# A change to a kernel

A Trainium2 kernel in raw Bass. Each change is traced through the code before it is run; then its result is given, and at the end why.

## The inputs

The reference program's inputs, by name, type and shape:

~~~text
x: float32 [8, 512, 256]
ctx_1024: float32 [8, 512, 256]
mask_Bx1xSxS2_ik1: int32 [8, 1, 512, 512]
L0_attn_ln_w: float32 [256]
L0_attn_ln_b: float32 [256]
L0_attn_in_proj_w: float32 [1288, 256]
L0_attn_conv_w: float32 [768, 4]
L0_attn_conv_b: float32 [768]
L0_attn_dt_bias: float32 [8]
L0_attn_A_log: float32 [8]
L0_attn_D: float32 [8]
L0_attn_norm_w: float32 [512]
L0_attn_out_proj_w: float32 [256, 512]
L0_xattn_adj: float32 [512, 512]
L0_xattn_Wq: float32 [256, 256]
L0_xattn_bq: float32 [256]
L0_xattn_Wk: float32 [256, 256]
L0_xattn_bk: float32 [256]
L0_xattn_Wv: float32 [256, 256]
L0_xattn_bv: float32 [256]
L0_xattn_Wo: float32 [256, 256]
L0_xattn_bo: float32 [256]
L0_ffn_tile_sigs: float32 [8, 32]
L0_ffn_W: float32 [8, 256, 256]
L0_ffn_b: float32 [8, 256]
~~~

## The kernel

This version passes the check below. Parts that the changes do not touch are left out, as marked.

~~~python
from contextlib import ExitStack
import numpy as np
import concourse.bass as bass
# ... lines 4 to 9 stand in the diff
ACT = mybir.ActivationFunctionType
AX = mybir.AxisListType
P = 128
B, S, E = 8, 512, 256
C = S // P
KE = E // P
# ... lines 16 to 18 left out
AH, AD = 16, 16
HG = 4
G = AH // HG
VW = 17
# ... lines 23 to 30 stand in the diff
OUT = AH + LAG
EVAC_DVE = (1, 5, 7, 11, 15)
NT = 8
# ... lines 34 to 36 left out
SEG = 32
SEGS = S // SEG + NT
BLOCKS = SEGS * SEG // P
PAIRS = BLOCKS * B // 2
ROW = B * E
# ... lines 42 to 45 left out
SUMMED = [max(i for i, (kk, n) in enumerate(PAIR) if kk == k) + 1 for k in range(BLOCKS)]
# ... lines 47 to 49 left out
STATS_AT = [(g, (2 * n, 2 * n + 1)) for g in range(STATS_IN, AHEAD) for n in range(B // 2)] + [(None, None)] * 10 + [(AHEAD, range(AHEAD))] + [
# ... lines 51 to 54 left out
RT = dict(slot=P, first=NT, seg_at=S // SEG, seg=SEGS, before=NT * NT, block_at=BLOCKS - 1, blk=BLOCKS, blk_slot=BLOCKS, pos1=C)
CONV_ORDER = (4, 5, 0, 1, 2, 3)
ROUTE_B = B - 2
# ... lines 58 to 166 left out
def schedule():
    when = {e: [[] for _ in range(SLOTS)] for e in ("sp", "pe", "act", "dve", "pool")}
    for e in when:
        todo = []
        for b in range(B):
            for stage, where in STAGES.items():
# ... lines 173 to 180 left out
                if e in where:
                    todo.append((where[e] + TICKS * UNITS * b, b, stage))
# ... lines 183 to 187 left out
S_BANKS = 3
# ... lines 189 to 199 left out
def build(nc, t):
    ctx = ExitStack()
    with ctx:
        def sb(name, shape, dt=F32):
# ... lines 204 to 211 stand in the diff
        triu = sb("triu", [P, P])
        stril = sb("stril", [P, P], F32R)
        ones = sb("ones", [P, P])
        nhalf = sb("nhalf", [P, 8])
        proj = sb("proj", [P, KE * CT * P + KE * DI + PRE * (DC - 1 + S)])
# ... lines 217 to 219 left out
        wout = sb("wout", [P, KI, E])
        wq, wk, wv, wo = (sb(n, [P, KE, E]) for n in ("wq", "wk", "wv", "wo"))
# ... lines 222 to 227 left out
        bq, bk = sb("bq", [P, KE]), sb("bk", [P, KE])
        bvb, bob = sb("bvb", [P, E]), sb("bob", [P, E])
        xio = sb("xio", [P, 2, C * E])
# ... lines 231 to 233 left out
        xnr = sb("xnr", [P, 2, C, E])
        xn, xr = xnr[:, 0, :, :], xnr[:, 1, :, :]
        x1, xq = sb("x1", [P, C, E]), xr
        xnT = sb("xnT", [P, KE, S])
        pre = proj[:, KE * CT * P + KE * DI:].rearrange("p (n s) -> p n s", n=PRE)
        xc = sb("xc", [P, CT, S])
        tsz = sb("tsz", [P, 2 * S + 2 * DI])
        th, sq, zs = tsz[:, 0:2 * S].rearrange("p (n s) -> p n s", n=2), tsz[:, 2 * S:2 * S + DI], tsz[:, 2 * S + DI:]
# ... lines 242 to 254 left out
        tap = ygT
        state = sb("state", [P, NH, HD])
        sdec = state
# ... lines 258 to 270 stand in the diff
        OTs = sb("OTs", [P, S])
        rden = sb("rden", [P, AH])
        On = sb("On", [P, 2, AH, AD])
        OnT = sb("OnT", [P, KE, P])
# ... lines 275 to 283 stand in the diff
            ams[0][:, :, :].rearrange("p c s -> p (c s)"), tsz[:, :], ams[1][:, :, :].rearrange("p c s -> p (c s)"), T[:, :, :].rearrange("p r s -> p (r s)"))]
        b_f = x3[:, :, :, :].rearrange("p o h d -> p (o h d)")[:, 0:BLOCKS * E].rearrange("p (k e) -> p k e", e=E)
        n_f, t_f = zt, xnT
# ... lines 287 to 290 left out
        ps = [ctx.enter_context(nc.psum_tensor(f"ps{i}", [P, 512], F32)) for i in range(S_BANKS)]
        pt = [ctx.enter_context(nc.psum_tensor(f"pt{i}", [P, 512], F32)) for i in range(2)]
        po = ctx.enter_context(nc.psum_tensor("po", [P, 512], F32))
# ... lines 294 to 306 stand in the diff
        sems = {n: sem(n) for n in PER}
        def at(name, b, k):
            return max(b * PER[name] + k, 0)
        def tile(name, b):
            return M_TILES.get((name, b), 0)
        def bank(name, b):
            return pm[tile(name, b) % M_BANKS]
        def full(name, b):
            return m_full[tile(name, b) % M_BANKS]
        def read(name, b):
            return m_read[tile(name, b) % M_BANKS]
# ... lines 318 to 321 left out
        def read_at(name, b):
            return full_at(name, b)
        def free_at(name, b):
            return tile(name, b) // M_BANKS
        step = {n: sem(n) for n in (
            "f_signs", "f_routed", "f_onehot", "f_tables", "f_rows", "f_w", "f_placed", "f_b",
            "f_stats", "f_mean_var", "f_var_eps", "f_rstd", "f_normed", "f_turned", "f_copied", "f_product", "f_sum", "f_biased", "f_x2_late", "f_out")}
        f_in = [sem(f"f_in{k}") for k in range(BLOCKS)]
        f_in_late = [sem(f"f_in_late{k}") for k in range(BLOCKS)]
        route_loads = sem("route_loads")
        rcol, _n = {}, 0
# ... lines 333 to 339 stand in the diff
            return ap[:, :], t[n].rearrange("(k p) -> p k", p=P)
        def matrix(ap, n):
            return ap[:, :, :], t[n].rearrange("(k p) n -> p k n", p=P)
# ... lines 343 to 348 left out
        kv_loads = [(column(bk, "bk"), kv_in), (row(bvb[:, :], "bv"), kv_in)]
        more_loads = [((sq[:, 0:P], t["stril"]), more_consts), (matrix(wz, "wz"), more_consts), (matrix(wout, "wout"), more_consts),
                      (column(nw, "norm_w"), more_consts), (row(dsk[:, :], "D"), more_consts), (matrix(wq, "wq"), more_consts),
                      (column(bq, "bq"), more_consts), (matrix(wo, "wo"), more_consts), (row(bob[:, :], "bo"), more_consts)]
        def total(which):
            return 16 * sum(1 for _, s_ in sp_loads + act_loads + kv_loads + more_loads if s_ is which)
        def unit(u):
            return u // AH, u % AH
        def evac_by(u):
            return "evac_dve" if u % AH in EVAC_DVE else "evac_act"
        def evac_at(u):
            return u // AH * (len(EVAC_DVE) if u % AH in EVAC_DVE else AH - len(EVAC_DVE)) + sum(1 for w in range(u % AH + 1) if (w in EVAC_DVE) == (u % AH in EVAC_DVE))
# ... lines 361 to 364 left out
        def conv_nth(mt, b):
            e = mt not in conv_split(b)[0]
            return sum(len(conv_split(i)[e]) for i in range(b)) + conv_split(b)[e].index(mt)
        def taps_at(mt, b, taps):
            return DC * conv_nth(mt, b) + taps if b >= 0 else 0
        with nc.allow_non_contiguous_dma("vectors of weights, once"), nc.Block() as block:
            @block.sync
            def _(sp):
                def load_x(b):
                    sp.dma_start(x_in[:, :, :], t["x"][b * S:(b + 1) * S, :].rearrange("(c p) e -> p c e", p=P)).then_inc(sems["x_loaded"], 16)
                def load_ctx(b):
                    sp.dma_start(ctx_in[:, :, :], t["ctxT"][b * E:(b + 1) * E, :].rearrange("(k p) s -> p k s", p=P)).then_inc(sems["ctx_loaded"], 16)
# ... lines 377 to 392 stand in the diff
                load_ctx(0)
                for (dst, src), loaded in kv_loads + more_loads:
                    sp.dma_start(dst, src).then_inc(loaded, 16)
                load_mask(0)
                load_mask(1)
                def m(stg, b):
                    k = stg[0]
                    if k == "ln2r" and b + 1 < B:
                        sp.wait_ge(sems["normed"], at("normed", b, C))
# ... lines 402 to 408 stand in the diff
                    if k == "mask" and b >= 2:
                        sp.wait_ge(sems["row_max"], at("row_max", b - 1, 0))
# ... lines 411 to 420 stand in the diff
                        load_ctx(b + 1)
# ... lines 422 to 439 stand in the diff
                        q = stg[1]
                        sp.wait_ge(read(stg, b), read_at(stg, b))
                        if b < LAST:
                            sp.dma_start(x2_early[q * P:(q + 1) * P, b * E:(b + 1) * E], x1[:, q, :]).then_inc(sems[f"x2_out{q % 2}"], 16)
                        else:
                            sp.dma_start(x2_late[q * P:(q + 1) * P, :], x1[:, q, :]).then_inc(step["f_x2_late"], 16)
                    if k == "fw":
                        last = latest([("bc", i) for i in range(CT)] + [("z", c) for c in range(C)], b)
                        sp.wait_ge(full(last, b), full_at(last, b))
                        sp.wait_ge(sems["conv_dve"], DC * sum(len(conv_split(i)[1]) for i in range(B)))
                        sp.wait_ge(sems["conv_pool"], DC * sum(len(conv_split(i)[0]) for i in range(B)))
# ... lines 451 to 456 left out
            def _(pe):
                def mm(out, lhsT, rhs, first, last):
                    return pe.matmul(out, lhsT, rhs, start=first, stop=last)
                def m(stg, b):
# ... lines 461 to 465 left out
                    if b == 0 and k == "cum":
                        pe.wait_ge(consts, total(consts))
                        pe.wait_ge(setup["dve"], 2)
# ... lines 469 to 472 left out
                    if b == 0 and k in ("seg", "x1", "q2"):
                        pe.wait_ge(setup["scaled"], 2 + KI)
# ... lines 475 to 481 left out
                    if k == "dt1":
                        if b == 0:
                            pe.wait_ge(setup["pad"], 1)
                        pe.wait_ge(read(("dtT",), b), free_at(("dtT",), b))
                        for kt in range(KE):
                            pe.wait_ge(read(("lnT", kt), b), read_at(("lnT", kt), b))
# ... lines 488 to 515 left out
                    if k == "k":
                        pe.wait_ge(sems["ctx_loaded"], at("ctx_loaded", b, 16))
                        ct = stg[1]
# ... lines 519 to 585 left out
                        pe.wait_ge(sems["query_normed"], at("query_normed", b, c + 1))
# ... lines 587 to 590 left out
                    if k == "q2":
                        c = stg[1]
                        pe.wait_ge(read(("xqT", c), b), read_at(("xqT", c), b))
# ... lines 594 to 614 left out
                    if k == "r3":
                        pe.wait_ge(step["f_tables"], 1)
                        pe.wait_ge(read(stg, b), free_at(stg, b))
                        for c in range(C):
                            ins = mm(bank(stg, b)[:, 0:BLOCKS], tmp[:, LEFT + c * P:LEFT + (c + 1) * P], tmp[:, RIGHT + c * BLOCKS:RIGHT + (c + 1) * BLOCKS], c == 0, c == C - 1)
# ... lines 620 to 627 left out
                    if k == "op":
                        q = stg[1]
                        pe.wait_ge(read(stg, b), free_at(stg, b))
                        pe.wait_ge(read(("ot", q), b), read_at(("ot", q), b))
                        for kt in range(KE):
                            ins = mm(bank(stg, b)[:, 0:E], OnT[:, kt, :], wo[:, kt, :], kt == 0, kt == KE - 1)
                        ins.then_inc(full(stg, b), 1)
                def score(a, u):
                    qt, h = unit(u)
                    if h == 0:
                        pe.wait_ge(sems[f"q_in{qt % 2}"], at(f"q_in{qt % 2}", a, 16 * 8 * (qt // 2 + 1)))
# ... lines 639 to 647 stand in the diff
                    for kt in range(C):
                        ins = pe.transpose(pt[u % 2][:, kt * P:(kt + 1) * P], T[:, u % RING, kt * P:(kt + 1) * P], ident[:, :])
                    ins.then_inc(sems["turned"], 1)
                def pv(a, n):
                    g = n % G
                    if a == 0 and n == 0:
                        pe.wait_ge(setup["sums"], 1)
                    if n == 0:
                        pe.wait_ge(sems["v_half"], at("v_half", a, 2))
                        for j in range(2):
                            pe.wait_ge(read(("v", j), a), read_at(("v", j), a))
                    for u in range(HG * n, HG * (n + 1)):
                        if u == HG * (n + 1) - 1 or evac_by(u) != evac_by(HG * (n + 1) - 1):
# ... lines 661 to 663 left out
                    for kt in range(C):
                        for hh in range(HG):
                            ins = pe.matmul(po[VT * hh:VT * hh + VW, g * P:(g + 1) * P], vas[a % 2][:, kt, g * HG + hh, :], PT[:, n % 2, hh, kt, :],
                                            start=(kt == 0), stop=(kt == C - 1), tile_position=(0, VT * hh), skip_group_check=True)
                    ins.then_inc(sems["pv"], 1)
                def turn_out(a, qt):
                    pe.wait_ge(sems["sums_out"], at("sums_out", a, qt + 1))
# ... lines 671 to 673 left out
                def pair(i):
                    pe.wait_ge(step["f_normed"], 2 * (i + 1))
                    pe.wait_ge(step["f_copied"], max(0, i - 1))
                    if i < 2:
                        pe.wait_ge(sems[evac_by(UNITS - 2 + i)], at(evac_by(UNITS - 2 + i), LAST, evac_at(UNITS - 2 + i)))
# ... lines 679 to 720 left out
            def _(act):
                for (dst, src), loaded in act_loads:
                    act.dma_start(dst, src).then_inc(loaded, 16)
                def m(stg, b):
# ... lines 725 to 727 left out
                    if b == 0 and k == "bc":
                        act.wait_ge(setup["dve"], 3)
                    if b == 0 and k == "k":
                        act.wait_ge(kv_in, total(kv_in))
                    if b == 0 and k == "q2":
                        act.wait_ge(setup["scaled"], 2 + KI)
                    if k == "lnT":
                        last = latest([("bc", i) for i in range(CT)] + [("z", c) for c in range(C)], b - 1)
                        act.wait_ge(full(last, b - 1), full_at(last, b - 1))
                        for kt in range(KE):
                            act.wait_ge(full(("lnT", kt), b), full_at(("lnT", kt), b))
                            act.activation(xnT[:, kt, :], bank(("lnT", kt), b)[:, :], ACT.Identity, bias=lnb[:, kt:kt + 1], scale=lnw[:, kt:kt + 1]).then_inc(read(("lnT", kt), b), 1)
# ... lines 740 to 745 left out
                    if k == "dt1":
                        act.wait_ge(sems["dt_step"], at("dt_step", b, 2))
                        act.activation(dts[:, 2, :, :], dts[:, 1, :, :], ACT.Exp, scale=-1.0).then_inc(sems["dt_exp"], 1)
                        if b == 0:
                            act.wait_ge(consts, total(consts))
                            act.activation(nega[:, :], alog[:, :], ACT.Exp).then_inc(setup["act"], 1)
                            act.wait_ge(setup["act"], 1)
                            act.mul(nega[:, :], nega[:, :], -1.0).then_inc(setup["act"], 1)
# ... lines 754 to 760 left out
                    if k == "z":
                        act.wait_ge(full(stg, b), full_at(stg, b))
                        if stg[1] == 0:
                            act.wait_ge(sems["k_low"], at("k_low", b, 2))
                        if stg[1] >= 2:
                            act.wait_ge(read(("z", stg[1] - 2), b), read_at(("z", stg[1] - 2), b))
                        act.activation(zt[:, stg[1] % 2, :], bank(stg, b)[:, :], ACT.Tanh, scale=0.5).then_inc(sems["z_tanh"], 1)
                    if k == "cum":
                        act.wait_ge(read(("inter", C - 1), b - 1), read_at(("inter", C - 1), b - 1))
# ... lines 770 to 772 left out
                    if k == "k":
                        act.wait_ge(sems["k_low"], at("k_low", b, 0))
                        for c in (C - 2, C - 1):
# ... lines 776 to 782 stand in the diff
                            act.wait_ge(full(("intra", c - 1), b), full_at(("intra", c - 1), b))
                        else:
# ... lines 785 to 788 left out
                    if k == "gx":
                        c = stg[1]
                        act.wait_ge(full(("xt", c), b), full_at(("xt", c), b))
                        if c:
                            act.wait_ge(read(("intra", c - 1), b), read_at(("intra", c - 1), b))
                        else:
                            act.wait_ge(read(("intra", C - 1), b - 1), read_at(("intra", C - 1), b - 1))
                        act.copy(xt[:, :, :].rearrange("p h d -> p (h d)"), bank(("xt", c), b)[:, :]).then_inc(read(("xt", c), b), 1)
                    if k == "gate":
                        c = stg[1]
                        if b == 0 and c == 0:
                            act.wait_ge(setup["scaled"], 2 + KI)
# ... lines 801 to 817 left out
                            act.wait_ge(full(("q", C - 1), b - 1), full_at(("q", C - 1), b - 1))
                        act.copy(xqT[:, :, :].rearrange("p k i -> p (k i)"), bank(("xqT", c), b)[:, 0:KE * P]).then_inc(read(("xqT", c), b), 1)
                    if k == "q2":
# ... lines 821 to 828 stand in the diff
                    if k == "ot":
                        q = stg[1]
                        act.wait_ge(full(stg, b), full_at(stg, b))
# ... lines 832 to 840 left out
                def evac(a, v):
                    n = v // HG
                    act.wait_ge(sems["turned"], at("turned", a, v + 1))
                    act.wait_ge(sems["pv"], at("pv", a, n - 1))
                    act.copy(PT[:, n % 2, v % HG, :, :].rearrange("p k i -> p (k i)"), pt[v % 2][:, :]).then_inc(sems["evac_act"], 1)
                def take_sums(a, qt):
                    act.wait_ge(sems["pv"], at("pv", a, G * (qt + 1)))
                    act.wait_ge(sems["sums_turned"], at("sums_turned", a, qt))
                    act.copy(OTs[:, :], po[:, :]).then_inc(sems["sums_out"], 1)
                def place(k, j):
                    if j == 0 and k == 0:
                        act.wait_ge(step["f_rows"], 1)
# ... lines 853 to 894 left out
            def route(dve, stg, b):
# ... lines 896 to 911 left out
                if stg[0] == "r1":
# ... lines 913 to 917 left out
                    dve.wait_ge(read(stg, b), read_at(stg, b))
# ... lines 919 to 921 left out
                if stg[0] == "r2":
# ... lines 923 to 927 left out
                    then(dve.tensor_tensor(before, over(segs, [P, NT, NT], 1), rcol["before"].rearrange("p (a b) -> p a b", b=NT), ALU.mult))
# ... lines 929 to 932 left out
                    dve.wait_ge(read(stg, b), read_at(stg, b))
# ... lines 934 to 954 left out
                if stg[0] == "r3":
# ... lines 956 to 958 left out
                    dve.wait_ge(read(stg, b), read_at(stg, b))
                    dve.tensor_copy(row_of[:, :], held).then_inc(step["f_rows"], 1)
            @block.vector
            def _(dve):
                dve.memset(wdt[:, :, NH:], 0.0).then_inc(setup["pad"], 1)
                dve.memset(nhalf[:, :], -0.5).then_inc(setup["dve"], 1)
# ... lines 965 to 973 stand in the diff
                        dve.wait_ge(consts, total(consts))
                        dve.tensor_scalar(cw[:, :, :], cw[:, :, :], 0.5, None, ALU.mult).then_inc(setup["dve"], 1)
                        dve.tensor_scalar(cb[:, :], cb[:, :], 0.5, None, ALU.mult).then_inc(setup["dve"], 1)
                    if k == "prep":
                        dve.wait_ge(more_consts, total(more_consts))
                        dve.tensor_scalar(bq[:, :], bq[:, :], AD ** -0.5, None, ALU.mult).then_inc(setup["scaled"], 1)
                        dve.tensor_copy(stril[:, :], sq[:, 0:P]).then_inc(setup["scaled"], 1)
                        for kt in range(KI):
                            dve.tensor_scalar(wout[:, kt, :], wout[:, kt, :], nw[:, kt:kt + 1], 0.5, ALU.mult, ALU.mult).then_inc(setup["scaled"], 1)
                    if k in ("r1", "r2", "r3"):
# ... lines 984 to 990 stand in the diff
                        dve.wait_ge(setup["act"], 2)
                    if b == 0 and k == "conv":
                        dve.wait_ge(setup["dve"], 5)
# ... lines 994 to 1004 left out
                    if k == "ln2":
# ... lines 1006 to 1008 left out
                        for c in range(C):
                            dve.tensor_scalar(xn[:, c, :], x_in[:, c, :], mv[:, c, 0:1], rs[:, c, 1:2], ALU.subtract, ALU.mult).then_inc(sems["normed"], 1)
                    if k == "ln2r":
                        if b:
                            dve.wait_ge(full(("xqT", C - 1), b - 1), full_at(("xqT", C - 1), b - 1))
                        for c in range(C):
                            dve.tensor_scalar(xr[:, c, :], x_in[:, c, :], mv[:, c, 0:1], rs[:, c, 0:1], ALU.subtract, ALU.mult).then_inc(sems["ln_x"], 1)
                    if k == "dt1":
# ... lines 1017 to 1019 left out
                        dve.wait_ge(read(("dt",), b), read_at(("dt",), b))
# ... lines 1021 to 1073 left out
                                ins.then_inc(sems["v_half"], 1)
# ... lines 1075 to 1079 left out
                        dve.tensor_scalar(ams[b % 2][:, c, :], ams[b % 2][:, c, :].bitcast(I32), 0, MASKED, ALU.is_equal, ALU.mult).then_inc(sems["mask_bias"], 1)
# ... lines 1081 to 1110 left out
                    if k == "intra":
# ... lines 1112 to 1117 left out
                        src = ti if c else xD
                        dve.tensor_tensor(ti[:, :, :], v3(bank(("intra", c), b)[:, :]), src[:, :, :], ALU.add).then_inc(read(("intra", c), b), 1)
# ... lines 1120 to 1128 left out
                    if k == "gate":
# ... lines 1130 to 1135 left out
                        dve.wait_ge(read(("intra", c), b), read_at(("intra", c), b))
                        dve.wait_ge(read(("z", c), b), read_at(("z", c), b))
# ... lines 1138 to 1143 left out
                    if k == "x1":
                        c = stg[1]
                        dve.wait_ge(full(("out", c), b), full_at(("out", c), b))
                        dve.wait_ge(sems["query_normed"], at("query_normed", b, c))
# ... lines 1148 to 1151 left out
                        dve.scalar_tensor_tensor(x1[:, c, :], bank(("out", c), b)[:, 0:E], rr[:, 0:1], xr[:, c, :], ALU.mult, ALU.add).then_inc(read(("out", c), b), 1)
                        dve.wait_ge(read(("out", c), b), read_at(("out", c), b))
                        dve.bn_stats(st2[:, :], x1[:, c, :]).then_inc(sems["stats2"], 1)
                        dve.wait_ge(sems["stats2"], at("stats2", b, c + 1))
                        dve.bn_aggr(mv2[:, :], st2[:, :]).then_inc(sems["mean_var2"], 1)
                        dve.wait_ge(sems["mean_var2"], at("mean_var2", b, c + 1))
                        dve.tensor_scalar(ve2[:, :], mv2[:, 1:2], EPS, None, ALU.add).then_inc(sems["var_eps2"], 1)
                    if k == "xq":
                        c = stg[1]
                        dve.wait_ge(sems["rstd2"], at("rstd2", b, c + 1))
                        dve.tensor_scalar(xq[:, c, :], x1[:, c, :], mv2[:, 0:1], r2[:, 0:1], ALU.subtract, ALU.mult).then_inc(sems["query_normed"], 1)
                    if k == "silu":
                        silu(b, stg[1])
# ... lines 1165 to 1185 stand in the diff
                        q = stg[1]
                        dve.wait_ge(full(stg, b), full_at(stg, b))
                        dve.wait_ge(sems["x1_bias"], at("x1_bias", b, q + 1))
                        dve.tensor_tensor(x1[:, q, :], bank(stg, b)[:, 0:E], x1[:, q, :], ALU.add).then_inc(read(stg, b), 1)
                def stats(g, rows):
                    done = sum(len(ROWS[i]) for i in range(g))
                    for o, (k, j) in enumerate(ROWS[g]):
                        if o in rows:
# ... lines 1194 to 1197 left out
                            dve.bn_stats(st_f[:, k, 6 * j:6 * (j + 1)], x_f[k][:, j * E:(j + 1) * E]).then_inc(step["f_stats"], 1)
                    for o, (k, j) in enumerate(ROWS[g]):
# ... lines 1200 to 1211 left out
                def normalise(i):
# ... lines 1213 to 1215 left out
                    for j in (2 * n, 2 * n + 1):
                        dve.tensor_scalar(n_f[:, i % 2, j % 2 * E:(j % 2 + 1) * E], x_f[k][:, j * E:(j + 1) * E], mv_f[:, k, 2 * j:2 * j + 1], r_f[:, k, j:j + 1],
                                          ALU.subtract, ALU.mult).then_inc(step["f_normed"], 1)
                    g, part = (STATS_AT[i] if i < len(STATS_AT) else (None, None))
# ... lines 1220 to 1223 left out
                def add_product(i):
# ... lines 1225 to 1228 left out
                    dve.tensor_tensor(two, ps[i % 2][:, :], two, ALU.add).then_inc(step["f_sum"], 1)
                def conv(b, mt):
                    src = pre[:, mt_order(mt) % PRE, :]
# ... lines 1232 to 1242 left out
                def take_max(a, u):
                    qt, h = unit(u)
                    if u == 0:
                        dve.wait_ge(sems["score_bias"], at("score_bias", a, 16))
                    dve.wait_ge(sems["turned"], at("turned", a, u + 1 - RING))
                    dve.wait_ge(sems["score"], at("score", a, u + 1))
                    dve.tensor_tensor_reduce(T[:, u % RING, :], ps[(a * UNITS + u) % S_BANKS][:, :], ams[a % 2][:, qt, :], -1.0, 3e38, ALU.add, ALU.min, nmx[:, u % RING:u % RING + 1]).then_inc(sems["row_max"], 1)
                def evac(a, v):
# ... lines 1251 to 1253 left out
                    dve.tensor_copy(PT[:, n % 2, v % HG, :, :].rearrange("p k i -> p (k i)"), pt[v % 2][:, :]).then_inc(sems["evac_dve"], 1)
                def norm_heads(a, qt):
                    dve.wait_ge(sems["sums_turned"], at("sums_turned", a, qt + 1))
                    if qt >= 2:
                        dve.wait_ge(full(("ot", qt - 2), a), full_at(("ot", qt - 2), a))
                    else:
                        dve.wait_ge(full(("ot", qt + 2), a - 1), full_at(("ot", qt + 2), a - 1))
                    po3 = po[:, :].rearrange("p (h v) -> p h v", h=AH)
                    dve.reciprocal(rden[:, :], po3[:, :, AD]).then_inc(sems["recip"], 1)
                    dve.wait_ge(sems["recip"], at("recip", a, qt + 1))
                    dve.tensor_tensor(On[:, qt % 2, :, :], po3[:, :, 0:AD], rden[:, :].rearrange("p (h o) -> p h o", o=1).broadcast_to([P, AH, AD]),
                                      ALU.mult).then_inc(sems["heads_normed"], 1)
                for s_ in range(SLOTS):
                    a, u = divmod(s_ - LEAD, UNITS)
                    if 0 <= a < B:
                        take_max(a, u)
                    a, v = divmod(s_ - LEAD - LAG, UNITS)
                    if 0 <= a < B and evac_by(v) == "evac_dve":
                        evac(a, v)
                    a, v = divmod(s_ - LEAD - OUT - 2, UNITS)
                    if 0 <= a < B and v % AH == 0:
                        norm_heads(a, v // AH)
# ... lines 1276 to 1283 left out
            @block.gpsimd
            def _(pool):
                for i in range(2):
# ... lines 1287 to 1292 stand in the diff
                        pool.wait_ge(setup["dve"], 5)
                    last = latest([("gb", C - 1), ("xt", C - 1), ("inter", C - 1)], b - 1)
                    pool.wait_ge(full(last, b - 1), full_at(last, b - 1))
                    pool.wait_ge(full(("out", C - 1), b - 1), full_at(("out", C - 1), b - 1))
                    pool.wait_ge(read(("bc", mt), b), read_at(("bc", mt), b))
                    pool.tensor_scalar(xc[:, mt, :], src[:, 0:S], cw[:, mt, 0:1], cb[:, mt:mt + 1], ALU.mult, ALU.add).then_inc(sems["conv_pool"], 1)
                    for j in range(1, DC):
                        pool.wait_ge(sems["conv_pool"], DC * n + j if j > 1 else DC * n)
                        pool.tensor_scalar(tap[:, :, :].rearrange("p k i -> p (k i)"), src[:, j:j + S], cw[:, mt, j:j + 1], 0.0, ALU.mult, ALU.add).then_inc(sems["tap_product"], 1)
# ... lines 1302 to 1304 left out
                def m(stg, b):
# ... lines 1306 to 1316 left out
                    if stg == ("am", C - 1):
                        pool.wait_ge(sems["mask_bias"], at("mask_bias", b, C))
                        pool.dma_start(ams[b % 2][:, :, :], t["adj"].rearrange("(c p) s -> p c s", p=P), accum_op=ALU.add).then_inc(sems["score_bias"], 16)
                    if k == "dmask":
# ... lines 1321 to 1324 left out
                        for hl in range(2):
                            pool.tensor_tensor(dmask[:, hl, :, :], triu[:, :].rearrange("p (o i) -> p o i", o=1).broadcast_to([P, NH, P]),
                                               dA2[:, hl, c, :].bitcast(F32).rearrange("p (h o) -> p h o", o=1).broadcast_to([P, NH, P]), ALU.mult).then_inc(sems["decay_mask"], 1)
                    if k == "gx":
                        c = stg[1]
                        pool.wait_ge(read(("xt", c), b), read_at(("xt", c), b))
# ... lines 1331 to 1365 left out
                        pool.wait_ge(sems["query_normed"], at("query_normed", b, c))
                        pool.wait_ge(sems["var_eps2"], at("var_eps2", b, c + 1))
                        pool.tensor_tensor(r2[:, :], ve2[:, :], nhalf[:, 0:1], ALU.pow).then_inc(sems["rstd2"], 1)
# ... lines 1369 to 1374 left out
                            pool.wait_ge(sems["k_out"], at("k_out", b + 1, 0))
# ... lines 1376 to 1396 left out
                        pool.wait_ge(sems["query_normed"], at("query_normed", b, c + 1))
                        pool.tensor_tensor(x1[:, c, :], x1[:, c, :], bob[:, :], ALU.add).then_inc(sems["x1_bias"], 1)
# ... lines 1399 to 1414 left out
                def bias(i):
# ... lines 1416 to 1482 left out
~~~

## The check

Each version is built for the chip and then run in the instruction-level simulator with its race detector on. The run must end, and the outputs must be finite and agree with the reference within bounds. A version can fail by a data race, a semaphore race, a deadlock, NaN or inf, wrong values, a read of memory that it has not written, or a refusal by the build. The simulator fills memory that was never written with NaN and refuses most reads of bytes that still belong to an earlier tile. The race detector takes semaphore waits and drains, with what follows from them, as order. Queue order serves between TensorE's matmuls and transposes, except in the row-tile case below; on another engine it does not order a compute instruction's write after an earlier compute instruction's read, whatever the distance. It also counts as data races, when nothing orders them, two engines on one PSUM bank and 32-partition quadrant, reads included; two matmuls from different row tiles of one tiling mode into one bank and quadrant; and two Pool instructions in which different Q7 cores both read or both write the same 16 partitions, the cores being counted from each operand's start partition. A wait on an engine's compute instruction covers its earlier compute instructions. Most reads of SBUF or PSUM bytes last written under another tensor's name are refused, padding included.

## Change 1, to the kernel above

~~~diff
--- before.py
+++ after.py
@@ -4,6 +4,7 @@
 from concourse import mybir
 F32 = mybir.dt.float32
 F32R = mybir.dt.float32r
+BF16 = mybir.dt.bfloat16
 I32 = mybir.dt.int32
 U32 = mybir.dt.uint32
 ALU = mybir.AluOpType
@@ -23,8 +24,10 @@
 VT = 32
 UNITS = C * AH
 GROUPS = C * G
-HP = AH // 2
 PRE = 3
+PARTS = 3
+Q_PART = (0, 0, 0, 1, 1, 1, 2, 2)
+K_PART = (0, 1, 2, 0, 1, 2, 0, 1)
 RING = 4
 LAG = 3
 PV = HG + LAG
@@ -204,8 +207,8 @@
             return ctx.enter_context(nc.sbuf_tensor(name, shape, dt))
         def sem(name):
             return ctx.enter_context(nc.semaphore(name))
-        q_d = nc.dram_tensor("q_d", (B, C, 2, E, P), F32, kind="Internal").ap()
-        k_d = nc.dram_tensor("k_d", (B, 2, E, S), F32, kind="Internal").ap()
+        q_d = nc.dram_tensor("q_d", (B, C, PARTS, E, P), BF16, kind="Internal").ap()
+        k_d = nc.dram_tensor("k_d", (B, PARTS, E, S), BF16, kind="Internal").ap()
         x2_early = nc.dram_tensor("x2_early", (S, LAST * E), F32, kind="Internal").ap()
         x2_late = nc.dram_tensor("x2_late", (S, E), F32, kind="Internal").ap()
         ident = sb("ident", [P, P])
@@ -258,13 +261,14 @@
         ss, se, rr = sb("ss", [P, 1]), sb("se", [P, 1]), sb("rr", [P, 1])
         st2, mv2, ve2, r2 = sb("st2", [P, 6]), sb("mv2", [P, 2]), sb("ve2", [P, 1]), sb("r2", [P, 1])
         kf = zt
-        kp = sb("kp", [P, 2, KE, S], F32R)
+        kp_room = sb("kp_room", [P, 2 * KE * S])
+        kp = kp_room[:, 0:PARTS * KE * S // 2].bitcast(BF16).rearrange("p (o k s) -> p o k s", o=PARTS, k=KE)
         xqT, qf = sb("xqT", [P, KE, P]), sb("qf", [P, KE, P])
-        qp = sb("qp", [P, 2, KE, P], F32R)
+        qp = sb("qp", [P, PARTS, KE, P], BF16)
         vas = [sb(f"va_{i}", [P, C, AH, VW]) for i in range(2)]
         ams = [sb(f"am_{i}", [P, C, S]) for i in range(2)]
-        q_st = sb("q_st", [P, 2, AH, P], F32R)
-        k_st = sb("k_st", [P, HP, S], F32R)
+        q_st = sb("q_st", [P, 2, AH, P], BF16)
+        k_st = sb("k_st", [P, AH, S], BF16)
         T = sb("T", [P, RING, S])
         nmx = sb("nmx", [P, RING])
         PT = sb("PT", [P, 2, HG, C, P])
@@ -275,9 +279,9 @@
         row_of, expert_of = sb("row_of", [P, BLOCKS], I32), sb("expert_of", [P, BLOCKS], I32)
         seg_expert = sb("seg_expert", [1, SEGS], I32)
         flat = PT[:, :, :, :, :].rearrange("p o h k i -> p (o h k i)")
-        rt = kp[:, :, :, :].rearrange("p o k s -> p (o k s)").bitcast(F32)[:, 528:528 + sum(RT.values())]
+        rt = kp_room[:, 528:528 + sum(RT.values())]
         w_f = proj[:, 0:KE * NT * E].rearrange("p (k t e) -> p k t e", k=KE, t=NT)
-        x_f = [kp[:, :, :, :].rearrange("p o k s -> p (o k s)").bitcast(F32), xnr[:, :, :, :].rearrange("p o c e -> p (o c e)"),
+        x_f = [kp_room[:, :], xnr[:, :, :, :].rearrange("p o c e -> p (o c e)"),
                xc[:, :, :].rearrange("p c s -> p (c s)")[:, 0:ROW], xio[:, :, :].rearrange("p i n -> p (i n)"),
                flat[:, 0:ROW], flat[:, ROW:2 * ROW]]
         seg_w = [ap.rearrange("p (j k e) -> p j k e", j=P // SEG, k=KE) for ap in (
@@ -294,13 +298,13 @@
         ident_in, ln_in, w_in, consts, kv_in, more_consts = (sem(n) for n in ("ident_in", "ln_in", "w_in", "consts", "kv_in", "more_consts"))
         m_full = [sem(f"m_full{k}") for k in range(M_BANKS)]
         m_read = [sem(f"m_read{k}") for k in range(M_BANKS)]
-        setup = {n: sem(f"setup_{n}") for n in ("act", "dve", "pool", "scaled", "pad", "zeros", "sums")}
+        setup = {n: sem(f"setup_{n}") for n in ("act", "dve", "pool", "scaled", "pad", "sums")}
         PER = dict(
             x_loaded=16, ctx_loaded=16, mask_loaded0=16, mask_loaded1=16, stats=C, mean_var=C, var_eps=2, rstd=1, normed=C, ln_x=C, residual=1,
             conv_pool=0, tap_product=0, conv_dve=0, tanh=CT, silu=CT, z_tanh=C, dt_step=12, dt_exp=1, dt_series=2, dt_ready=4, gram_masked=C, decay_mask=2 * C, L=2 * C,
             weights=C, x_dt=C, x_decayed=C - 1, x_D=C, y_inter=C - 1, y_gated=C, sumsq=C, meansq=C, gate_rstd=C, state_decayed=C - 2,
-            stats2=C, mean_var2=C, var_eps2=C, rstd2=C, query_normed=C, x1_bias=C, k_high=2, k_low=2, q_biased=C, q_high=C, q_low=C,
-            v_half=2, mask_bias=C, score_bias=16, k_out=16 * 4, q_out=16 * 4 * C,
+            stats2=C, mean_var2=C, var_eps2=C, rstd2=C, query_normed=C, x1_bias=C, k_biased=2, k_rest=2, k_mid=2, k_low=2, q_high=C, q_biased=2 * C, q_rest=C, q_mid=C, q_low=C,
+            v_half=2, mask_bias=C, score_bias=16, k_out=16 * 2 * PARTS, q_out=16 * 2 * PARTS * C,
             k_in0=16 * 8, k_in1=16 * 8, k_in2=16 * 8, k_in3=16 * 8, q_in0=16 * 16, q_in1=16 * 16, score=UNITS, row_max=UNITS, probs=UNITS, turned=UNITS, evac_act=C * (AH - len(EVAC_DVE)), evac_dve=C * len(EVAC_DVE),
             pv=GROUPS, sums_out=C, sums_turned=C, recip=C, heads_normed=C,
             x2_out0=16 * 2, x2_out1=16 * 2)
@@ -333,7 +337,7 @@
         for _k, _w in RT.items():
             rcol[_k] = rt[:, _n:_n + _w]
             _n += _w
-        tmp = kp[:, :, :, :].rearrange("p o k s -> p (o k s)").bitcast(F32)
+        tmp = kp_room[:, :]
         pos_e, sig_e = tmp[0:PD, 0:S], tmp[0:PD, S:S + NT]
         LEFT, RIGHT, OH, ST = 0, 800, 960, 1000
         def column(ap, n):
@@ -377,16 +381,13 @@
                 def load_mask(b):
                     sp.dma_start(ams[b % 2][:, :, :].bitcast(I32), t["mask"][b * S:(b + 1) * S, :].rearrange("(c p) s -> p c s", p=P)).then_inc(sems[f"mask_loaded{b % 2}"], 16)
                 def k_in(b, g):
-                    for r, hl in enumerate((0, 1, 0, 1)):
-                        src = k_d[b, hl, g * HG * AD:(g + 1) * HG * AD, :].rearrange("(n h d) s -> h d n s", h=2, d=AD)
-                        for h in range(2):
-                            sp.dma_start(k_st[(4 * h + r) * AD:(4 * h + r + 1) * AD, HG // 2 * g:HG // 2 * (g + 1), :].bitcast(F32),
-                                         src[h]).then_inc(sems[f"k_in{g}"], 16)
+                    for r, part in enumerate(K_PART):
+                        src = k_d[b, part, g * HG * AD:(g + 1) * HG * AD, :].rearrange("(h d) s -> d h s", d=AD)
+                        sp.dma_start(k_st[r * AD:(r + 1) * AD, HG * g:HG * (g + 1), :], src).then_inc(sems[f"k_in{g}"], 16)
                 def q_in(b, c):
-                    for r, hl in enumerate((0, 0, 1, 1)):
-                        src = q_d[b, c, hl].rearrange("(n h d) s -> h d n s", h=2, d=AD)
-                        for h in range(2):
-                            sp.dma_start(q_st[(4 * h + r) * AD:(4 * h + r + 1) * AD, c % 2, :, :].rearrange("p (n h) i -> p h n i", h=2)[:, h, :, :].bitcast(F32), src[h]).then_inc(sems[f"q_in{c % 2}"], 16)
+                    for r, part in enumerate(Q_PART):
+                        src = q_d[b, c, part].rearrange("(h d) s -> d h s", d=AD)
+                        sp.dma_start(q_st[r * AD:(r + 1) * AD, c % 2, :, :], src).then_inc(sems[f"q_in{c % 2}"], 16)
                 load_x(0)
                 for (dst, src), loaded in sp_loads:
                     sp.dma_start(dst, src).then_inc(loaded, 16)
@@ -402,7 +403,7 @@
                         sp.wait_ge(sems["residual"], at("residual", b, 1))
                         load_x(b + 1)
                     if k == "rload":
-                        sp.wait_ge(sems["k_out"], at("k_out", b, 16 * 4))
+                        sp.wait_ge(sems["k_out"], at("k_out", b, 16 * 2 * PARTS))
                         sp.dma_start(pos_e, t["pe"]).then_inc(route_loads, 16)
                         sp.dma_start(sig_e, t["sigs"]).then_inc(route_loads, 16)
                         sp.dma_start(rt, t["rt"]).then_inc(route_loads, 16)
@@ -411,10 +412,12 @@
                         load_mask(b)
                     if k == "ksplit":
                         sp.wait_ge(sems["k_low"], at("k_low", b, 2))
-                        sp.wait_ge(sems["k_high"], at("k_high", b, 2))
-                        for hl in range(2):
+                        sp.wait_ge(sems["k_mid"], at("k_mid", b, 2))
+                        for ct in range(KE):
+                            sp.wait_ge(read(("k", ct), b), read_at(("k", ct), b))
+                        for part in range(PARTS):
                             for kt in range(KE):
-                                sp.dma_start(k_d[b, hl, kt * P:(kt + 1) * P, :], kp[:, hl, kt, :].bitcast(F32)).then_inc(sems["k_out"], 16)
+                                sp.dma_start(k_d[b, part, kt * P:(kt + 1) * P, :], kp[:, part, kt, :]).then_inc(sems["k_out"], 16)
                     if stg == ("v", 1) and b + 1 < B:
                         last = latest([("k", 0), ("k", 1), ("v", 0), ("v", 1)], b)
                         sp.wait_ge(full(last, b), full_at(last, b))
@@ -422,18 +425,20 @@
                     if k == "qsplit":
                         c = stg[1]
                         sp.wait_ge(sems["q_low"], at("q_low", b, c + 1))
+                        sp.wait_ge(sems["q_mid"], at("q_mid", b, c + 1))
                         sp.wait_ge(sems["q_high"], at("q_high", b, c + 1))
-                        for hl in range(2):
+                        sp.wait_ge(read(("q", c), b), read_at(("q", c), b))
+                        for part in range(PARTS):
                             for kt in range(KE):
-                                sp.dma_start(q_d[b, c, hl, kt * P:(kt + 1) * P, :], qp[:, hl, kt, :].bitcast(F32)).then_inc(sems["q_out"], 16)
+                                sp.dma_start(q_d[b, c, part, kt * P:(kt + 1) * P, :], qp[:, part, kt, :]).then_inc(sems["q_out"], 16)
                     if k == "kin":
                         g = stg[1]
-                        sp.wait_ge(sems["k_out"], at("k_out", b, 16 * 4))
+                        sp.wait_ge(sems["k_out"], at("k_out", b, 16 * 2 * PARTS))
                         sp.wait_ge(sems["score"], at("score", b, -AH + HG * (g + 1)))
                         k_in(b, g)
                     if k == "qin":
                         c = stg[1]
-                        sp.wait_ge(sems["q_out"], at("q_out", b, 16 * 4 * (c + 1)))
+                        sp.wait_ge(sems["q_out"], at("q_out", b, 16 * 2 * PARTS * (c + 1)))
                         sp.wait_ge(sems["score"], at("score", b, AH * (c - 1)))
                         q_in(b, c)
                     if k == "op":
@@ -639,9 +644,7 @@
                     if qt == 0 and h % HG == 0:
                         pe.wait_ge(sems[f"k_in{h // HG}"], at(f"k_in{h // HG}", a, 16 * 8))
                     pe.wait_ge(sems["row_max"], at("row_max", a, u + 1 - S_BANKS))
-                    if a == 0 and u == 0:
-                        pe.wait_ge(setup["zeros"], 4)
-                    mm(ps[(a * UNITS + u) % S_BANKS][:, :], q_st[:, qt % 2, h, :], k_st[:, h // 2, :], True, True).then_inc(sems["score"], 1)
+                    mm(ps[(a * UNITS + u) % S_BANKS][:, :], q_st[:, qt % 2, h, :], k_st[:, h, :], True, True).then_inc(sems["score"], 1)
                 def turn(a, u):
                     pe.wait_ge(sems["probs"], at("probs", a, u + 1))
                     pe.wait_ge(sems[evac_by(u - 2)], at(evac_by(u - 2), a, evac_at(u - 2)))
@@ -776,7 +779,11 @@
                             act.wait_ge(read(("z", c), b - 1), read_at(("z", c), b - 1))
                         ct = stg[1]
                         act.wait_ge(full(("k", ct), b), full_at(("k", ct), b))
-                        act.activation(kf[:, ct, :], bank(("k", ct), b)[:, :], ACT.Identity, bias=bk[:, ct:ct + 1]).then_inc(read(("k", ct), b), 1)
+                        act.activation(kf[:, ct, :], bank(("k", ct), b)[:, :], ACT.Identity, bias=bk[:, ct:ct + 1]).then_inc(sems["k_biased"], 1)
+                        act.wait_ge(sems["k_out"], at("k_out", b, 0))
+                        if b == ROUTE_B + 1:
+                            act.wait_ge(step["f_rows"], 1)
+                        act.activation(kp[:, 0, ct, :], bank(("k", ct), b)[:, :], ACT.Identity, bias=bk[:, ct:ct + 1]).then_inc(read(("k", ct), b), 1)
                     if k == "seg":
                         c = stg[2]
                         if c:
@@ -821,8 +828,12 @@
                         c = stg[1]
                         act.wait_ge(full(("q", c), b), full_at(("q", c), b))
                         act.wait_ge(sems["q_low"], at("q_low", b, c))
-                        act.activation(qf[:, 0, :], bank(("q", c), b)[:, 0:P], ACT.Identity, bias=bq[:, 0:1], scale=AD ** -0.5).then_inc(sems["q_biased"], 1)
-                        act.activation(qf[:, 1, :], bank(("q", c), b)[:, P:2 * P], ACT.Identity, bias=bq[:, 1:2], scale=AD ** -0.5).then_inc(read(("q", c), b), 1)
+                        for kt in range(KE):
+                            act.activation(qf[:, kt, :], bank(("q", c), b)[:, kt * P:(kt + 1) * P], ACT.Identity, bias=bq[:, kt:kt + 1], scale=AD ** -0.5).then_inc(sems["q_biased"], 1)
+                        act.wait_ge(sems["q_out"], at("q_out", b, 16 * 2 * PARTS * c))
+                        for kt in range(KE):
+                            ins = act.activation(qp[:, 0, kt, :], bank(("q", c), b)[:, kt * P:(kt + 1) * P], ACT.Identity, bias=bq[:, kt:kt + 1], scale=AD ** -0.5)
+                            ins.then_inc(sems["q_high"] if kt == 0 else read(("q", c), b), 1)
                     if k == "r0":
                         act.wait_ge(route_loads, 16 * 3)
                         act.activation(sig_e, sig_e, ACT.Sign).then_inc(step["f_signs"], 1)
@@ -965,9 +976,6 @@
                 dve.memset(ones[:, :], 1.0).then_inc(setup["dve"], 1)
                 dve.memset(pre[:, :, 0:DC - 1], 0.0).then_inc(setup["dve"], 1)
                 dve.memset(po[:, :], 0.0).then_inc(setup["sums"], 1)
-                for i in range(2):
-                    for h in range(2):
-                        dve.memset(q_st[(1 - h) * P // 2:(2 - h) * P // 2, i, :, :].rearrange("p (n h) q -> p h n q", h=2)[:, h, :, :].bitcast(F32), 0.0).then_inc(setup["zeros"], 1)
                 def m(stg, b):
                     k = stg[0]
                     if k == "cwb":
@@ -984,7 +992,7 @@
                         route(dve, stg, b)
                     if b == 0 and k == "v":
                         dve.wait_ge(kv_in, total(kv_in))
-                        dve.wait_ge(setup["pool"], 4)
+                        dve.wait_ge(setup["pool"], 5)
                     if b == 0 and k == "dt1":
                         dve.wait_ge(consts, total(consts))
                     if b == 0 and stg == ("dt2", 3):
@@ -1165,21 +1173,26 @@
                     if k == "conv":
                         conv(b, stg[1])
                     if k == "ksplit":
-                        dve.wait_ge(sems["k_out"], at("k_out", b, 0))
                         for ct in range(KE):
+                            dve.wait_ge(sems["k_biased"], at("k_biased", b, ct + 1))
                             dve.wait_ge(read(("k", ct), b), read_at(("k", ct), b))
-                            dve.tensor_copy(kp[:, 0, ct, :], kf[:, ct, :]).then_inc(sems["k_high"], 1)
+                            dve.tensor_tensor(kf[:, ct, :], kf[:, ct, :], kp[:, 0, ct, :], ALU.subtract).then_inc(sems["k_rest"], 1)
                         for ct in range(KE):
-                            dve.wait_ge(sems["k_high"], at("k_high", b, ct + 1))
-                            dve.tensor_tensor(kp[:, 1, ct, :], kf[:, ct, :], kp[:, 0, ct, :].bitcast(F32), ALU.subtract).then_inc(sems["k_low"], 1)
+                            dve.wait_ge(sems["k_rest"], at("k_rest", b, ct + 1))
+                            dve.tensor_copy(kp[:, 1, ct, :], kf[:, ct, :]).then_inc(sems["k_mid"], 1)
+                        for ct in range(KE):
+                            dve.wait_ge(sems["k_mid"], at("k_mid", b, ct + 1))
+                            dve.tensor_tensor(kp[:, 2, ct, :], kf[:, ct, :], kp[:, 1, ct, :], ALU.subtract).then_inc(sems["k_low"], 1)
                     if k == "qsplit":
                         c = stg[1]
-                        dve.wait_ge(sems["q_out"], at("q_out", b, 16 * 4 * c))
-                        dve.wait_ge(sems["q_biased"], at("q_biased", b, c + 1))
+                        dve.wait_ge(sems["q_biased"], at("q_biased", b, 2 * (c + 1)))
+                        dve.wait_ge(sems["q_high"], at("q_high", b, c + 1))
                         dve.wait_ge(read(("q", c), b), read_at(("q", c), b))
-                        dve.tensor_copy(qp[:, 0, :, :], qf[:, :, :]).then_inc(sems["q_high"], 1)
-                        dve.wait_ge(sems["q_high"], at("q_high", b, c + 1))
-                        dve.tensor_tensor(qp[:, 1, :, :], qf[:, :, :], qp[:, 0, :, :].bitcast(F32), ALU.subtract).then_inc(sems["q_low"], 1)
+                        dve.tensor_tensor(qf[:, :, :], qf[:, :, :], qp[:, 0, :, :], ALU.subtract).then_inc(sems["q_rest"], 1)
+                        dve.wait_ge(sems["q_rest"], at("q_rest", b, c + 1))
+                        dve.tensor_copy(qp[:, 1, :, :], qf[:, :, :]).then_inc(sems["q_mid"], 1)
+                        dve.wait_ge(sems["q_mid"], at("q_mid", b, c + 1))
+                        dve.tensor_tensor(qp[:, 2, :, :], qf[:, :, :], qp[:, 1, :, :], ALU.subtract).then_inc(sems["q_low"], 1)
                     if k == "fs":
                         stats(stg[1], (2 * stg[2], 2 * stg[2] + 1))
                     if k == "op":
@@ -1287,6 +1300,7 @@
                     pool.memset(vas[i][:, :, :, :], 0.0).then_inc(setup["pool"], 1)
                     pool.wait_ge(setup["pool"], 2 * i + 1)
                     pool.memset(vas[i][:, :, :, AD:AD + 1], 1.0).then_inc(setup["pool"], 1)
+                pool.memset(kp_room[:, PARTS * KE * S // 2:], 0.0).then_inc(setup["pool"], 1)
                 def conv(b, mt):
                     src, n = pre[:, mt_order(mt) % PRE, :], conv_nth(mt, b)
                     if b == 0:
~~~

### Trace

1. Diff in order.
   - BF16, PARTS=3 and Q_PART/K_PART added; HP removed.
   - q_d, k_d: three bf16 parts.
   - kp_room: 2048 fp32 columns, kp a bf16 view of the first 1536. qp, q_st, k_st turn bf16; k_st gets one slot per head.
   - rt, x_f[0], tmp: views of kp_room.
   - `setup["zeros"]` removed. PER: new k_biased, k_rest, k_mid, q_rest, q_mid; q_biased=2*C; k_out=96; q_out=96*C.
   - SP: k_in, q_in, rload, ksplit, qsplit, kin, qin.
   - PE: score loses the zeros wait and indexes k_st by h.
   - ACT: k and q2 also write part 0 into kp and qp.
   - DVE: q_st memsets removed; the wait on setup pool becomes 5; ksplit and qsplit form parts 1 and 2.
   - Pool: a memset of kp_room[:, 1536:].

2. Shapes and space. PARTS*KE*S//2 = 3*2*512/2 = 1536 fp32 columns, which is 3072 bf16 = 3*2*512, so the rearrange fits. kp_room keeps 8192 bytes; qp falls from 2048 to 1536; q_st from 16384 to 8192; k_st stays at 16384 (16*512*2). The total shrinks. The bitcast from 4-byte to 2-byte elements starts at column 0 with a unit step, aligned; it is a size-changing view, and the printed lines show no other. The Trainium skill does not say how the builder treats it, so a small risk remains.

3. Does q_st have unwritten rows now that the memsets are gone? q_in writes `q_st[r * AD:(r + 1) * AD, c % 2, :, :]` for r = 0..7: rows 0-15, ..., 112-127, all 16 heads. Source [16,16,128] matches. k_in for g=3 writes heads 12..15 on the same eight row groups, source [16,4,512]. All 128 partitions are written before the score, which waits for `k_in{g}` at 16*8 (8 DMAs) and `q_in` at 128*(qt//2+1). PER q_in0 = 256 holds c=0 and c=2. The removed zeros wait guarded only those memsets.

4. Product pairs: (0,0),(0,1),(0,2),(1,0),(1,1),(1,2),(2,0),(2,1). Only 2·2 is missing, around 2^-32 relative. Both operands index head h alone, so no other head enters the contraction of 128. Both operands are bf16 and the result is fp32 in PSUM, within one bank. Precision holds.

5. DRAM counts. ksplit issues 3*2 = 6 DMAs, 96 per batch; kin waits b*96+96. qsplit gives 96 per c; qin waits for 96*(c+1) past b*384. The printed Pool wait `at("k_out", b + 1, 0)` scales with PER. k_st reuse: `-AH + HG * (g + 1)` asks that the previous batch's last-qt scores for heads up to 4g+3 be done. q_st slot reuse asks AH*(c-1), the end of qt c-2. Both hold.

6. K chain on ACT, b=0: kf[ct] written, k_biased 1 then 2; k_out wait 0; kp[0,ct] written, read(k,ct) incremented. DVE waits on both, then kf -= kp0 (k_rest), kp1 = bf16(kf) after k_rest, kp2 = kf - kp1 after k_mid. The in-place subtract has identical input and output patterns. Mixed fp32/bf16 SBUF streams are converted by the engine, and both start at partition 0.
   For b=1: could ACT overwrite kp0 while DVE or DMA still reads? k_out ≥ 96 means all six DMAs completed, and SP issued them after k_low 2, which follows DVE's reads. DVE dropped its own k_out wait, but its first kp write follows read(k,·), which follows ACT's k_out wait. kf reuse is guarded by ACT's printed `at("k_low", b, 0)`, and z by `at("k_low", b, 2)`; k_low is DVE's last kf access.

7. PSUM: the k bank is now read twice by ACT and only the second read increments m_read; that increment covers the first. One increment per tile remains, so the rotation counts stay right. For q, `ins.then_inc(... if kt == 0 else read(...))` gives one q_high and one read per c.

8. Q chain. c=0, b=0: q_biased 2, q_high 1, read. DVE waits for 2, 1 and read. c=1: ACT waits q_low 1 before qf, then q_out 96 before qp. c=3, b=7: q_biased wait 7*8+8=64, the last increment. SP waits on q_low, q_mid, q_high and read(q), so every part is finished before the DMAs read it. DVE's write of qp1 is behind ACT's q_out wait through q_high. No cycle shows in this chain; where SP's qsplit(c-1) stands against ACT's q2(c) is in the omitted STAGES.

9. Routing scratch in kp_room. RT sums to 128+8+4+24+64+5+6+6+4 = 249, so rt is 528..776. rload at b=6 waits k_out at 7*96, hence after all kp readers. At b=7 ACT writes kp0 (columns 0..511) while routing might be unfinished: `if b == ROUTE_B + 1: act.wait_ge(step["f_rows"], 1)` precedes it. f_rows is on DVE's last routing copy, after its wait for the r3 matmul result, so the PE reads are covered as well. DVE's kp1/kp2 writes over columns 512..1535 follow read(k), which follows f_rows: its own earlier reads are ordered by a semaphore rather than by queue.
   Can this wait close a cycle? Only if DVE's r3 for b=6, or something it waits for, stands behind work needing ACT's k of b=7 or ACT instructions after it. Those positions are in omitted lines, so no cycle can be shown.

10. Tail of kp_room. x_f[0] uses 2048 columns, while kp writes only 1536. The Pool memset fills 1536..2047, setup pool 5; the counts run 1,2,3,4,5 and DVE waits 5 at v, b=0. Any later user comes many stages afterwards. The stale lower columns hold pairs of finite bf16 values, finite as fp32 too. All views carry the name kp_room, so no foreign-name read arises. The memset starts at partition 0, as the others do, so each core keeps its own partitions.

11. Weighing. Reads, writes and counts close on the printed lines. The riskiest new access is ACT's write of kp[:, 0] at b=7 over the routing scratch, closed by the f_rows wait; its place in the omitted schedule leaves some deadlock risk, and the size-changing bitcast leaves a little build risk. The forecast is that the version passes.

Verdict before the run: it passes the check (chance of passing: 77 in 100).

### Result

The version passed the check. It also gave the right result on a Trainium2 chip.

## Why change 1 passed

A near version produced NaN or inf:

~~~text
NonfiniteError: kp_room has 1498 nan elements, 4.571533203125%
~~~

From that version to this one:

~~~diff
--- before.py
+++ after.py
@@ -993,5 +993,5 @@
                     if b == 0 and k == "v":
                         dve.wait_ge(kv_in, total(kv_in))
-                        dve.wait_ge(setup["pool"], 4)
+                        dve.wait_ge(setup["pool"], 5)
                     if b == 0 and k == "dt1":
                         dve.wait_ge(consts, total(consts))
@@ -1301,4 +1301,5 @@
                     pool.wait_ge(setup["pool"], 2 * i + 1)
                     pool.memset(vas[i][:, :, :, AD:AD + 1], 1.0).then_inc(setup["pool"], 1)
+                pool.memset(kp_room[:, PARTS * KE * S // 2:], 0.0).then_inc(setup["pool"], 1)
                 def conv(b, mt):
                     src, n = pre[:, mt_order(mt) % PRE, :], conv_nth(mt, b)
~~~

The easiest place to break is the tail of `kp_room`. `kp` now covers fp32 columns 0 to 1535, because `PARTS * KE * S // 2` is 1536, while `x_f[0]` is still all 2048 columns. Before the change, the fp32 `kp` filled all 2048 with its two parts, so every byte held a finite value before routing used the room. Now no K part writes columns 1536 to 2047.

The Pool line `pool.memset(kp_room[:, PARTS * KE * S // 2:], 0.0)` fills them, and `dve.wait_ge(setup["pool"], 5)` orders that fill before DVE's later work. The near version differs only in lacking the memset and waiting for 4. Its run reported 1498 NaN elements in `kp_room`, and 4.571533203125% makes the view 32768 elements, the size of one [128, 256] row block such as `bn_stats` takes from `x_f[0]`. Most of that view had been written. The failing read is likely in the final stage, where some slots keep old contents, but the message does not name the instruction and the lines that fill `x_f` are left out.

The deciding rule comes from the check: memory never written holds NaN. The columns left bare come from the code. This version also gave the right result on a chip; the near version's chip behaviour is not run.

The trace in hindsight. The forecast was right. Step 10 decided it: `x_f[0]` spans 2048 columns, `kp` writes 1536, and the Pool memset covers the other 512 behind a wait of 5. Step 9 is false where it gives the RT sum as 249 and says "so rt is 528..776": `seg_at` is 512 // 32 = 16, not 4, so the sum is 261 and `rt` covers columns 528 to 788, both included. Its ordering argument does not use that number. The pass settles the doubts over the bitcast in step 2 and over a deadlock in steps 8 and 9, which rested on omitted schedule lines. "Any later user comes many stages afterwards" in step 10 was also taken from unprinted positions.

To carry over. When a change narrows what one view writes in a buffer that other views reuse in full, compare the columns written with the widest reused view, and find the write that covers the difference and the wait that orders it.
